# A change to a kernel

A Trainium2 kernel in raw Bass. Each change is traced through the code before it is run; then its result is given, and at the end why.

## The inputs

From the reference program:

~~~python
kernel_name = 'mk_vit_tower_cls_d1_tok_img256_r4_bac19c'
~~~

The reference program's inputs, by name, type and shape:

~~~text
x: float32 [8, 64, 128, 64]
cls_tok: float32 [1, 1, 64]
L0_tok_W: float32 [64, 1152]
L0_attn_WQ: float32 [64, 64]
L0_attn_WK: float32 [64, 64]
L0_attn_WV: float32 [64, 64]
L0_ffn_Wr: float32 [64, 8]
L0_ffn_br: float32 [8]
L0_ffn_W1: float32 [8, 64, 64]
L0_ffn_b1: float32 [8, 64]
L0_ffn_g1: float32 [8, 64]
L0_ffn_be1: float32 [8, 64]
L0_ffn_m1: float32 [8, 64]
L0_ffn_v1: float32 [8, 64]
L0_ffn_W2: float32 [8, 64, 64]
L0_ffn_b2: float32 [8, 64]
L0_ffn_g2: float32 [8, 64]
L0_ffn_be2: float32 [8, 64]
L0_ffn_m2: float32 [8, 64]
L0_ffn_v2: float32 [8, 64]
L0_ffn_Wo: float32 [8, 64, 64]
L0_ffn_bo: float32 [8, 64]
~~~

## The kernel

This version passes the check below. Parts that the changes do not touch are left out, as marked.

~~~python
from contextlib import ExitStack
import numpy as np
import concourse.bass as bass
from concourse import mybir
F32 = mybir.dt.float32
F32R = mybir.dt.float32r
ALU = mybir.AluOpType
ACT = mybir.ActivationFunctionType
AX = mybir.AxisListType.X
NB, C, T, V = 8, 64, 128, 64
D = 64
NTOK = 16
PATCH = 16
STEP = 8
S = V * NTOK
# ... lines 16 to 20 left out
NEXP, NPAIR = 8, 4
CH = 512
QG = 4
SCALE = 1.0 / np.sqrt(D)
# ... lines 25 to 36 left out
def tower(nc, x, cls_tok, tok_W, WQ, WK, WV, Wr, br, W1, b1, g1, be1, m1, v1,
# ... lines 38 to 45 left out
    with ctx:
        XW = sb("XW", [128, NPAIR * (S + 128)])
        X1 = sb("X1", [128, 4096])
        X = [x_[:, 0:4096].rearrange("p (j r v) -> p j r v", j=16, r=4) for x_ in (XW, X1)]
        WB = XW[:, 0:4096].rearrange("p (e s) -> p e s", e=NEXP)
        Z = sb("Z", [128, S])
# ... lines 52 to 58 left out
        bo2 = sb("bo2", [64, 2, D])
# ... lines 60 to 67 left out
        PT = [sb(f"PT{g}", [128, 4 * (g + 1), CH]) for g in range(2)]
        UT = sb("UT", [128, CH])
# ... lines 70 to 73 left out
        E2T = sb("E2T", [128, NB, CH])
        h1 = [h_.rearrange("p (c a s) -> p c a s", c=2, a=NPAIR)
              for h_ in (sb("h1", [128, 2 * NPAIR * CH])[:, :], X1[:, :])]
# ... lines 77 to 93 left out
        W1f = sb("W1f", [128, NEXP * D])
        W2f = sb("W2f", [128, NPAIR, D])
        Wof = sb("Wof", [128, NEXP, D])
        c2sel = sb("c2sel", [64, NEXP * 24])
# ... lines 98 to 104 left out
        s1, c1 = bn_s[:, 0, :], bn_c[:, 0, :]
# ... lines 106 to 129 left out
        dgs, s2B = Hs[:, 0:CH], Hs[:, CH:CH + NPAIR * D]
# ... lines 131 to 134 left out
        wT = EPs[:, 0:CH]
        wTc = EPs[0:NEXP, CH:CH + 128]
        e2tok = e232[:, :, :].rearrange("p (i c) d -> p c i d", c=2)
        O32 = [xc, xc2]
        t2 = [[PT[1][:, e, :] for e in range(NEXP)],
              [(EPs[:, CH * e:CH * e + CH] if e < 4 else t2b[:, e - 4, :]) for e in range(NEXP)]]
        yT = [UT, Z[:, 0:CH]]
        Sp = [pb(f"Sp{i}", [128, 2 * CH]) for i in range(2)]
# ... lines 143 to 152 stand in the diff
        ld_xa = [sem(f"ld_xa{q}") for q in range(2)]
        eye2_done, turn_low, turn_high, turn_pad, wodd_ready, wevn_ready, odd_done = (
            sem(n) for n in "eye2_done turn_low turn_high turn_pad wodd_ready wevn_ready odd_done".split())
        y_ready, z_done, zt_ready, h_done = (
            sem(n) for n in "y_ready z_done zt_ready h_done".split())
# ... lines 158 to 163 left out
        s_ready, negm_done, exp_done, tri_done, p_done, pt_ready, pt_done = (
            sem(n) for n in "s_ready negm_done exp_done tri_done p_done pt_ready pt_done".split())
# ... lines 166 to 172 left out
        e2_done, facc_done, e2t_ready, e2t_done = (
            sem(n) for n in "e2_done facc_done e2t_ready e2t_done".split())
        passed_pool, passed_dve, passed_pe = (
            sem(n) for n in "passed_pool passed_dve passed_pe".split())
        l1_ready, h1_done, l2_ready, t_done = (
            sem(n) for n in "l1_ready h1_done l2_ready t_done".split())
        l3_ready, y_done, ysum_done, tr_ready, o_done, hw_done = (
            sem(n) for n in "l3_ready y_done ysum_done tr_ready o_done hw_done".split())
        oc_done = sem("oc_done")
        st_out = [sem(f"st_out{i}") for i in range(2)]
        once = {
            "pool_steps": """const_set const_set const_set const_set ag_z gwp_z bo_z wr_z u0_z pick_made pick_made pick_made c_var c_rstd bn_var bn_m bn_rstd bn_scale bn_ms bn_shift
                bn_c2z bn_diag bn_w2
                k_h1 k_h2 t_pvs k_var k_rstd t_varA t_rstdA t_varB t_rstdB c_t""".split(),
            "act_steps": """c_sq a_copied a_copied a_copied a_copied bn_Tc c_e0Tc
# ... lines 188 to 197 stand in the diff
        def nth(step, n):
            engine, = (steps for steps in once.values() if step in steps)
            return [0, *(place + 1 for place, name in enumerate(engine) if name == step)][max(n, 0)]
        def up_to_last(batches):
            return min(batches, NB) if isinstance(batches, int) else batches
        def at(value):
            return max(value, 0) if isinstance(value, int) else value
# ... lines 205 to 215 left out
        def l2_bank(b, p):
            if (b, p) == (0, 1):
                return yP[0]
# ... lines 219 to 223 left out
        def _(sp):
# ... lines 225 to 228 left out
            def load_first(b):
                src = x[b, :, :, :].rearrange("c (j h r) v -> c j h (r v)", h=2, r=4)
                for js, done in ((slice(0, 9), ld_xa[b]), (slice(9, 16), ld_x[b])):
# ... lines 232 to 243 left out
            for half in range(2):
                sp.dma_start(W1f[64 * half:64 * half + 64, :].rearrange("p (e h) -> p e h", e=NEXP),
                               W1.rearrange("e d h -> d e h")).then_inc(ld_ffn, 16)
            for half in range(2):
                sp.dma_start(W2f[64 * half:64 * half + 64, :, :],
                               W2.rearrange("(a s) h k -> s h a k", s=2)[half, :, :, :]).then_inc(ld_ffn, 16)
            sp.dma_start(Wof[0:64, :, :], Wo.rearrange("e h k -> h e k")).then_inc(ld_ffn, 16)
            for s in range(2):
                sp.dma_start(Wof[64:128, 1 - s:NEXP:2, :], Wo.rearrange("(a s) h k -> s h a k", s=2)[s, :, :, :]).then_inc(ld_ffn, 16)
            sp.wait_ge(pool_steps, nth("wr_z", 1))
            for c in range(2):
                sp.dma_start(WrB[64 * c:64 * c + 64, NEXP * c:NEXP * c + NEXP], Wr).then_inc(ld_ffn, 16)
            for c in range(2):
                sp.dma_start(bo2[NEXP * c:NEXP * c + NEXP, c, :], bo).then_inc(ld_ffn, 16)
            sp.dma_start(brB[:, :], br.rearrange("(a e) -> a e", a=1).to_broadcast([128, NEXP])).then_inc(ld_ffn, 16)
# ... lines 259 to 275 left out
        def _(pool):
# ... lines 277 to 283 left out
            pool.memset(bo2[:, :, :], 0.0).then_inc(pool_steps, 1)
# ... lines 285 to 383 left out
            def body(b, q, first=False, last=False, after_pairs=False):
                late, end = 1 if first else 0, 1 if last else 0
# ... lines 386 to 434 left out
            for name, half in (("A", slice(0, QG)), ("B", slice(QG, NT))):
                pool.wait_ge(dve_steps, nth("t_ss" + name, 1))
                pool.tensor_scalar(st2[:, 2, half], st2[:, 1, half], 1.0 / D, EPS_LN, ALU.mult, ALU.add).then_inc(pool_steps, 1)
                pool.wait_ge(pool_steps, nth("t_var" + name, 1))
                pool.tensor_tensor(st2[:, 3, half], st2[:, 2, half], cst[:, 8:8 + QG], ALU.pow).then_inc(pool_steps, 1)
            def resid(b, c):
                hb = Hb(b, QG * c, QG)
                pool.tensor_tensor(hb, hb, wob[:, QG * c:QG * c + QG, :], ALU.add).then_inc(hw_done, 1)
# ... lines 443 to 446 left out
            pool.tensor_tensor(h2c[:, :], h2c[:, :], wob[0:8, NT, :], ALU.add).then_inc(hw_done, 1)
# ... lines 448 to 451 left out
        def _(act):
            def copy(dst, src):
                return act.activation(dst, src, ACT.Copy)
# ... lines 455 to 461 left out
            copy(sumO[:, 0:4, :], Sp[0][:, 0:4 * D].rearrange("p (r d) -> p r d", d=D)).then_inc(odd_done, 1)
            copy(sumO[64:128, 4, :], Sp[0][64:128, 4 * D:5 * D]).then_inc(odd_done, 1)
            act.wait_ge(dve_steps, nth("c_cent", 1))
            act.activation(e0B[:, :], c1B[:, :], ACT.Square).then_inc(act_steps, 1)
            act.wait_ge(pe_steps, nth("a_ready", 1))
            for i in range(2):
                copy(A32[:, i, :], M1[:, 0:D]).then_inc(act_steps, 1)
            copy(AT32[:, :], M1[0:64, D:2 * D]).then_inc(act_steps, 1)
            copy(WVT[:, :], M1[:, 2 * D:3 * D]).then_inc(act_steps, 1)
            def z_copy(b):
                act.wait_ge(y_ready, at(b + 1))
                act.wait_ge(zt_ready, at(b))
                copy(Zv, M0[:, :].rearrange("p (n v) -> p v n", n=NTOK)).then_inc(z_done, 1)
            def h_copy(b):
                act.wait_ge(zt_ready, at(b + 1))
                copy(Hb(b).rearrange("p (c i) d -> p c i d", c=2), M0[:, :].rearrange("p (i c d) -> p c i d", c=2, d=D))\
                    .then_inc(h_done, 1)
# ... lines 479 to 481 left out
            def et_copy(b, q, bank=M1):
                act.wait_ge(et_ready, at(b + 1))
                copy(eT[q][:, :], bank[:, 0:CH]).then_inc(et_done, 1)
            def sr_copy(b, q, place_=PTp[1][:, 384:384 + 2 * NT]):
                act.wait_ge(sr_ready, at(b + 1))
                act.wait_ge(a0_done, at(2 * (b - 1)))
                act.activation(sr[q][:, :, :], place_.rearrange("p (t s) -> p t s", s=2), ACT.Copy,
                               scale=-SCALE).then_inc(sr_done, 1)
            def g_copies(b, q):
                act.wait_ge(g_ready, at(b + 1))
                copy(G[q][:, 0:CH], PTp[0][:, :]).then_inc(g0_done, 1)
                copy(G[q][:, CH:S], PTp[1][:, :]).then_inc(g1_done, 1)
            def g_copy(b, q, first=False):
                act.wait_ge(g_ready, at(b + 1))
                if first:
                    copy(G[q][:, 0:CH], M1[:, :]).then_inc(g0_done, 1)
                copy(G[q][:, CH:S], PTp[0][:, :]).then_inc(g1_done, 1)
                if not first:
                    copy(G[q][:, 0:CH], M1[:, :]).then_inc(g0_done, 1)
            def expo(b, q, t):
                act.wait_ge(negm_done, at(8 * b + t + 1))
                act.wait_ge(p_done, at(8 * b + t - 1))
                n = 128 * t
                act.activation(EP[:, t % 2, n:n + 128], W4[t % 4][:, n:n + 128], ACT.Exp, bias=negm[q][:, t:t + 1],
                               scale=-1.0).then_inc(exp_done, 1)
                if t > 0:
                    act.activation(EP[:, t % 2, 0:n], W4[t % 4][:, 0:n], ACT.Exp, bias=negm[q][:, t:t + 1],
                                   scale=-1.0).then_inc(left_done, 1)
            def pt_copy(b, t):
                for i, k0, n in chunks(t):
# ... lines 512 to 515 left out
                    copy(PT[g][:, k0:k0 + n, 128 * tq:128 * tq + 128],
                         PTp[i % 2][:, 0:128 * n].rearrange("p (k q) -> p k q", q=128)).then_inc(pt_done, 1)
            def u_copy(b, g):
                act.wait_ge(u_ready, at(2 * b + g + 1))
                act.wait_ge(o_ready, at(2 * b + g - 1))
                if g == 0:
                    act.wait_ge(pool_steps, nth("u0_z", 1))
                    copy(U2[0][0:64, :], M1[0:64, :]).then_inc(u_done, 1)
                    copy(U2[0][64:128, 128:CH], M1[64:128, 128:CH]).then_inc(u_done, 1)
                else:
                    copy(U2[1][:, :], M1[:, :]).then_inc(u_done, 1)
# ... lines 527 to 530 left out
                act.wait_ge(n2_cent, at(b + 1))
                act.wait_ge(e2t_ready, at(b))
                act.activation(e232[:, :, :], xc2[:, :, :], ACT.Square).then_inc(n2_sq, 1)
# ... lines 534 to 542 stand in the diff
            h_copy(0)
            act.wait_ge(pe_steps, nth("c_e0T", 1))
            copy(e0T[:, :], M1[0:64, 3 * D:3 * D + 128]).then_inc(act_steps, 1)
            ln1_sq(0, 0)
            act.wait_ge(pe_steps, nth("bn_rows", 1))
            copy(s2B, Q0[:, 0:NPAIR * D]).then_inc(act_steps, 1)
            act.wait_ge(pool_steps, nth("bn_c2z", 1))
            for s, c2 in enumerate((Q0, Q1)):
                act.activation(negc2[0:64, s:NEXP:2], c2[0:64, 256:260], ACT.Copy, scale=-1.0).then_inc(act_steps, 1)
                act.activation(negc2[64:128, 1 - s:NEXP:2], c2[64:128, 256:260], ACT.Copy, scale=-1.0).then_inc(act_steps, 1)
            for s, c2 in enumerate((Q0[0:64, 256:260], Q1[0:64, 256:260])):
                copy(c2sel[:, 25 * s + 8::50], c2).then_inc(act_steps, 1)
            et_copy(0, 0)
            g_copy(0, 0, first=True)
            act.wait_ge(pe_steps, nth("c_vec", 1))
            act.wait_ge(pool_steps, nth("ag_z", 1))
            for c in range(2):
                copy(agT[64 * c:64 * c + 64, 2 * c:2 * c + 2], Q0[64 * c:64 * c + 64, 384:386]).then_inc(act_steps, 1)
            copy(ag[:, :, :], Q0[:, 0:2 * D].rearrange("p (a d) -> p a d", a=2)).then_inc(act_steps, 1)
            copy(v0B[:, :], Q0[:, 2 * D:3 * D]).then_inc(act_steps, 1)
# ... lines 563 to 565 left out
            def pairs(b, q):
# ... lines 567 to 575 left out
                et_copy(b + 1, 1 - q, Sp[0])
# ... lines 577 to 588 left out
                pt_copy(b, 6)
                expo(b + 1, 1 - q, 0)
                pt_copy(b, 7)
# ... lines 592 to 597 stand in the diff
                    if t > 0:
# ... lines 599 to 604 stand in the diff
                        et_copy(b + 1, 1 - q)
                    if t == 4 + late and not last:
                        g_copy(b + 1, 1 - q)
                    if t == 7 and y_next:
                        z_copy(b + 2)
                    if t == 0 and after_pairs:
# ... lines 611 to 615 left out
                    if t == 7 and y_next:
# ... lines 617 to 619 left out
                    if t == late and not last and not after_pairs:
                        ln1_sq(b + 1, 1 - q)
                    if not first:
# ... lines 623 to 634 stand in the diff
                        if t == 7 and last:
                            class_exp(b, 1)
                            e2t_copy(b - 1, M0)
                        elif t == 7:
                            e2t_copy(b - 1, M1)
                    if t == 5:
# ... lines 641 to 659 stand in the diff
            ln1_sq(2, 0)
            with act.Fori(0, NB // 2 - 2) as j:
                pairs(2 * j + 1, 1)
                pairs(2 * j + 2, 0)
            pairs(NB - 3, 1)
            body(NB - 2, 0, y_next=False, after_pairs=True)
            body(NB - 1, 1, last=True, y_next=False)
# ... lines 667 to 670 left out
            act.wait_ge(pe_steps, nth("t_u46", 1))
            act.wait_ge(o_ready, 2 * NB - 2)
            copy(UT[:, 0:3 * 128], M1[:, 0:3 * 128]).then_inc(act_steps, 1)
            pt_copy(b, NT - 1)
            last_sq("A", slice(0, QG))
            act.wait_ge(pe_steps, nth("t_u7", 1))
            copy(UT[:, 3 * 128:CH], M0[:, 0:128]).then_inc(act_steps, 1)
            h1_half(0, 3, 0)
            act.wait_ge(pe_steps, nth("k_eT", 1))
            copy(e2cT[:, :], PTp[0][0:64, 128:136]).then_inc(act_steps, 1)
            copy(f64[:, :], PTp[0][0:64, 144:272]).then_inc(act_steps, 1)
            last_sq("B", slice(QG, NT))
            h1_half(0, 3, 1)
            h1_pair(1, 0)
            h1_pair(1, 1)
            e2t_copy(b, M1)
            h1_pair(1, 2)
            act.wait_ge(dve_steps, nth("q_sub", 1))
            act.activation(gl9[:, :, :], gl9[:, :, :], ACT.Exp).then_inc(act_steps, 1)
            h1_pair(1, 3)
            act.wait_ge(pe_steps, nth("q_wT", 1))
            copy(wT[:, 0:256], M0[:, 0:256]).then_inc(act_steps, 1)
# ... lines 693 to 703 stand in the diff
            h1_pair(2, 1)
            for b in range(1, NB):
                y_copy(b - 1)
                for n in range(6 + 4 * b, min(10 + 4 * b, NPAIR * NB)):
                    h1_pair(n // NPAIR, n % NPAIR)
            y_copy(NB - 1)
        @block.vector
        def _(dve):
            dve.wait_ge(ld_first, 32)
            dve.tensor_tensor(eye2[:, :], ident[:, 0:D], ident[:, D:2 * D], ALU.add).then_inc(eye2_done, 1)
# ... lines 714 to 722 left out
            dve.tensor_scalar(c1B[:, :], c0B[:, :], st[:, 0, 0:1], None, ALU.add).then_inc(dve_steps, 1)
            dve.wait_ge(wevn_ready, 1)
            dve.wait_ge(odd_done, 2)
            sumE = Sp[0][:, CH:CH + 5 * D].rearrange("p (r d) -> p r d", d=D)
            dve.tensor_tensor(Wef[:, 0:4, 0, :], sumE[:, 0:4, :], sumO[:, 0:4, :], ALU.add).then_inc(dve_steps, 1)
# ... lines 728 to 733 left out
            def ln1_centre(b):
                dve.wait_ge(h_done, at(b + 1))
# ... lines 736 to 740 left out
                dve.tensor_tensor(xc[:, :, :], Hb(b), bc(st[:, 0, :], D), ALU.add).then_inc(n1_cent, 1)
# ... lines 742 to 754 left out
            def smax(b, q, t):
                dve.wait_ge(s_ready, at(8 * b + t + 1))
                dve.wait_ge(pt_ready, at(NCH * (b - 1) + 2 * t + 6 if t < 4 else NCH * b + t - 3))
                dve.tensor_scalar(W4[t % 4], Sp[t % 2][:, :], -SCALE, sr[q][:, place(t), 0:1], ALU.mult, ALU.min,
                                  accum_out=negm[q][:, t:t + 1]).then_inc(negm_done, 1)
            def mask(b, q, t):
# ... lines 761 to 764 left out
                dve.scalar_tensor_tensor(out=W4[t % 4][:, 0:n], in0=W4[t % 4][:, 0:n], scalar=0.0, in1=EP[:, t % 2, 0:n],
                                         op0=ALU.not_equal, op1=ALU.mult,
                                         accum_out=rsum[q][:, t:t + 1]).then_inc(p_done, 1)
            def class_arg(b, q, g):
                ts = slice(QG * g, QG * g + QG)
                dve.wait_ge(negm_done, at(8 * b + 4 * g + 4))
                dve.scalar_tensor_tensor(out=pz[:, 0, :], in0=sr[q][:, g:NT:2, 0], scalar=-1.0, in1=negm[q][:, ts],
                                         op0=ALU.mult, op1=ALU.add).then_inc(p0_arg, 1)
            def p0_rest(b, q, g):
# ... lines 774 to 778 left out
                dve.wait_ge(p_done, at(8 * b + 4 * g + 4))
                dve.scalar_tensor_tensor(out=pz[:, 3, :], in0=rsum[q][:, ts], scalar=EPS_SUM, in1=pz[:, 2, :],
                                         op0=ALU.add, op1=ALU.add).then_inc(tot_done, 1)
# ... lines 782 to 791 left out
            def ln2_centre(b):
# ... lines 793 to 798 left out
                dve.tensor_tensor(xc2[:, :, :], Hb(b), bc(st2[:, 0, :], D), ALU.add).then_inc(n2_cent, 1)
# ... lines 800 to 812 left out
            def class_max():
                dve.wait_ge(pe_steps, nth("k_r0T", 1))
                dve.tensor_reduce(clsS[:, 0:1], M0[0:8, 0:128], AX, ALU.min).then_inc(dve_steps, 1)
                dve.wait_ge(dve_steps, nth("k_max", 1))
                dve.tensor_scalar(clsS[:, 1:2], w00[0:8, 0:1], -SCALE, clsS[:, 0:1], ALU.mult, ALU.min).then_inc(dve_steps, 1)
                dve.wait_ge(dve_steps, nth("k_max2", 1))
                dve.scalar_tensor_tensor(out=clsS[:, 2:3], in0=w00[0:8, 0:1], scalar=SCALE, in1=clsS[:, 1:2],
                                         op0=ALU.mult, op1=ALU.add).then_inc(dve_steps, 1)
            def class_weight():
# ... lines 822 to 824 left out
                dve.wait_ge(dve_steps, nth("k_p0", 1))
                dve.tensor_scalar(clsS[:, 5:6], clsS[:, 4:5], EPS_SUM, None, ALU.add).then_inc(dve_steps, 1)
                dve.wait_ge(dve_steps, nth("k_tot", 1))
                dve.reciprocal(clsS[:, 5:6], clsS[:, 5:6]).then_inc(dve_steps, 1)
                dve.wait_ge(dve_steps, nth("k_rc", 1))
                dve.tensor_tensor(clsS[:, 6:7], clsS[:, 4:5], clsS[:, 5:6], ALU.mult).then_inc(dve_steps, 1)
            def class_centre():
                dve.wait_ge(pool_steps, nth("k_h2", 1))
                dve.reduce_sum(clsS[:, 7:8], h2c[:, :], AX).then_inc(dve_steps, 1)
                dve.wait_ge(dve_steps, nth("k_sum", 1))
                dve.tensor_scalar(clsS[:, 8:9], clsS[:, 7:8], -1.0 / D, None, ALU.mult).then_inc(dve_steps, 1)
                dve.wait_ge(dve_steps, nth("k_mean", 1))
                dve.tensor_scalar(ccx[:, :], h2c[:, :], clsS[:, 8:9], None, ALU.add).then_inc(dve_steps, 1)
# ... lines 838 to 870 left out
            def body(b, q, first=False, last=False, y_next=True, after_pairs=False):
                late, end = 1 if first else 0, 1 if last else 0
                for t in range(NT):
                    if t < NT - 1 and not (t == 0 and after_pairs):
# ... lines 875 to 877 left out
                    if not (t < 2 and after_pairs):
# ... lines 879 to 881 left out
                    if not last:
                        if t == late and not after_pairs:
                            ln1_centre(b + 1)
                        if t == (0 if after_pairs else 1 + late):
# ... lines 886 to 890 left out
                    if not first:
# ... lines 892 to 895 left out
                        if t == 2 + end:
                            o_norm(b - 1, 1)
                        if t == 3 + end:
                            ln2_centre(b - 1)
                        if t == 5 and not last:
                            ln2_ss(b - 1)
                    if t == 4:
# ... lines 903 to 912 stand in the diff
                        ln2_e(b - 1)
                    if last:
# ... lines 915 to 937 left out
            body(NB - 2, 0, y_next=False, after_pairs=True)
            body(NB - 1, 1, last=True, y_next=False)
            b = NB - 1
            p0_rest(b, 1, 1)
            def last_centre(name, half):
                dve.tensor_scalar(st2[:, 0, half], st2[:, 0, half], -1.0 / D, None, ALU.mult).then_inc(dve_steps, 1)
                dve.wait_ge(dve_steps, nth("t_mean" + name, 1))
                dve.tensor_tensor(xc2[:, half, :], Hb(b, half.start, QG), bc(st2[:, 0, half], D), ALU.add).then_inc(dve_steps, 1)
# ... lines 946 to 948 left out
            def last_add(t, o):
                dve.scalar_tensor_tensor(out=H[:, b, D * t:D * t + D], in0=o, scalar=pz[:, 3, t - QG:t - QG + 1],
                                         in1=H[:, b, D * t:D * t + D], op0=ALU.mult, op1=ALU.add,
# ... lines 952 to 961 left out
            dve.wait_ge(pe_steps, nth("t_o46", 1))
# ... lines 963 to 967 left out
            dve.wait_ge(pe_steps, nth("t_o7", 1))
# ... lines 969 to 972 left out
            dve.wait_ge(e2t_done, NB - 1)
            dve.wait_ge(facc_done, NB - 1)
            dve.tensor_tensor(facc[:, 0, :], facc[:, 0, :], E2T[:, b - 1, :], ALU.add).then_inc(facc_done, 1)
            dve.wait_ge(e2t_ready, NB - 1)
            last_e(0, A).then_inc(dve_steps, 1)
            dve.wait_ge(pe_steps, nth("c_l1", 1))
            dve.tensor_tensor(h1c[:, :, :], PTp[1][:, 352:384].rearrange("p (a n) -> p a n", n=8), bc(s1, 8), ALU.mult).then_inc(dve_steps, 1)
            dve.wait_ge(dve_steps, nth("c_hs", 1))
            dve.tensor_tensor(h1c[:, :, :], h1c[:, :, :], bc(c1, 8), ALU.add).then_inc(dve_steps, 1)
# ... lines 982 to 984 left out
            dve.wait_ge(pe_steps, nth("q_lf", 1))
            dve.scalar_tensor_tensor(out=gl9[:, :, :], in0=M0[:, 0:72].rearrange("p (t e) -> p t e", e=NEXP), scalar=1.0 / NB,
                                     in1=bct(brB[:, :], 9), op0=ALU.mult, op1=ALU.add).then_inc(dve_steps, 1)
            dve.wait_ge(pe_steps, nth("q_lg", 1))
            dve.wait_ge(dve_steps, nth("q_lga", 1))
            dve.scalar_tensor_tensor(out=gl9[:, 0:NT, :], in0=M0[:, 0:64].rearrange("p (t e) -> p t e", e=NEXP),
                                     scalar=1.0 / NB, in1=gl9[:, 0:NT, :], op0=ALU.mult, op1=ALU.add).then_inc(dve_steps, 1)
# ... lines 992 to 995 left out
            dve.wait_ge(pe_steps, nth("c_l2", 1))
# ... lines 997 to 1051 left out
        def _(pe):
            ON = dict(start=True, stop=True)
# ... lines 1054 to 1074 left out
            def y_part(b, n, j0):
# ... lines 1076 to 1080 left out
                for c in range(2):
                    vs = slice(32 * c, 32 * c + 32)
                    rows = slice(64 * c, 64 * c + 64)
# ... lines 1084 to 1122 left out
            def g_pair(b, q, late=0):
                pe.wait_ge(et_done, at(b + 1))
                pe.wait_ge(pt_done, at(NCH * (b - 1) + 3 + 2 * late))
                for c in range(2):
                    rows = slice(64 * c, 64 * c + 64)
# ... lines 1128 to 1140 left out
            def g_quarters(b, q):
# ... lines 1142 to 1144 left out
                for s in range(2):
                    for c in range(2):
                        rows = slice(64 * c, 64 * c + 64)
# ... lines 1148 to 1154 left out
            def score(b, q, t):
# ... lines 1156 to 1161 left out
                for s in range(2):
                    for c in range(2):
                        rows = slice(64 * c, 64 * c + 64)
# ... lines 1165 to 1197 left out
            def u_group(b, q, g, lo=0, hi=None, paired=False):
# ... lines 1199 to 1205 left out
                elif lo == 0:
# ... lines 1207 to 1210 left out
                    else:
                        pe.wait_ge(e2t_done, at(b))
# ... lines 1213 to 1225 left out
            def e2_turn(b, bank, paired=False):
                pe.wait_ge(e2_done, at(b + 1))
                if paired:
                    pe.wait_ge(negm_done, at(8 * (b + 2) + 1))
# ... lines 1230 to 1237 left out
            for row in (0, 64):
                pe.matmul(M1[row:row + 64, 0:D], qkv[:, 0, :], qkv[:, 1, :], **ON)
                ins = pe.matmul(M1[row:row + 64, 2 * D:3 * D], qkv[:, 2, :], ident[0:64, 0:64], **ON)
# ... lines 1241 to 1253 left out
            for s in range(2):
                pe.matmul(Q0[64 * s:64 * s + 64, 0:NPAIR * D], onesf[:, 0:64],
                          dgs.rearrange("p (a n) -> p a n", a=NPAIR)[:, :, 64 * s:64 * s + 64], **ON)
            for c in range(2):
                for s in range(2):
                    rows = slice(64 * s, 64 * s + 64)
                    ins = pe.matmul((Q0, Q1)[s][64 * c:64 * c + 64, 256:260], ident[rows, rows], bn_c[rows, 1, :], **ON)
# ... lines 1261 to 1267 left out
            for c in range(2):
                pe.matmul(Q0[64 * c:64 * c + 64, 384:385], AT32[:, :], e0T[:, 0:1], **ON)
            pe.matmul(Q0[:, 385:386], A32[0:64, :, :], e0T[:, 0:1], **ON)
            pe.matmul(Q0[:, 0:D], e0T[:, :], AT32[:, :], **ON)
            pe.matmul(Q0[:, D:2 * D], e0T[:, :], A32[0:64, 0, :], **ON)
            pe.matmul(Q0[:, 2 * D:3 * D], e0T[:, :], WVT[0:64, :], **ON).then_inc(pe_steps, 1)
            score(0, 0, 0)
            pe.wait_ge(act_steps, nth("c_ag", 2))
            sr_turn(0, 0)
            pe.wait_ge(act_steps, nth("c_vecc", 2))
# ... lines 1278 to 1303 stand in the diff
                    if t < NT - 2:
                        score(b, q, t + 2)
                    if t == 0 and first:
# ... lines 1307 to 1312 left out
                        if t >= NT - 2:
                            score(b + 1, 1 - q, t - (NT - 2))
                    if t == 1 and last:
# ... lines 1316 to 1327 stand in the diff
                        for n in ((), (0, 1) if first else (1,), (2, 3), (4,), (5,), (6,), (7,), ())[t]:
                            y_piece(b + 2, q, n)
                        if t == 7:
                            z_turn(b + 2)
                    if t == 3 + late and not last:
                        g_pair(b + 1, 1 - q, late)
                    if t == 4 + late:
# ... lines 1335 to 1355 stand in the diff
                        pe.wait_ge(h1_done, 2)
                        pe.transpose(M0[0:8, 0:128], r0min[:, :], ident[:, :]).then_inc(pe_steps, 1)
            def pairs(b, q, y_more=True):
# ... lines 1359 to 1387 left out
                p_turn(b, 7, paired=True)
                e2_turn(b - 1, Sp[0], paired=True)
# ... lines 1390 to 1395 stand in the diff
            y_piece(3, 1, 1)
            with pe.Fori(0, NB // 2 - 2) as j:
                pairs(2 * j + 1, 1)
                pairs(2 * j + 2, 0)
            pairs(NB - 3, 1, y_more=False)
            body(NB - 2, 0, y_next=False)
# ... lines 1402 to 1423 stand in the diff
                elif b == 0 and p == 1:
                    pe.wait_ge(dve_steps, nth("q_wbc", 1))
# ... lines 1426 to 1429 left out
                if (b, p) == (NB - 2, 3):
                    pe.wait_ge(h1_done, 8 * (NB - 1) + 6)
                pe.wait_ge(h1_done, at(8 * b + 2 * p + 2))
                for c in range(2):
                    for s in range(2):
                        rows = slice(64 * s, 64 * s + 64)
                        half = 64 * (1 - s if c else s)
                        ins = pe.matmul(l2_bank(b, p)[c][half:half + 64, :], W2f[rows, p, :], h1[b % 2][rows, c, p, :], **ON)
                        if s == 1:
                            ins.then_inc(l2_ready, 1)
            def layer3(b, j):
# ... lines 1441 to 1445 left out
                elif j == 0:
                    pe.wait_ge(h1_done, 8 * NB)
# ... lines 1448 to 1454 stand in the diff
                for c in range(2):
                    for h in range(2):
                        rows = slice(64 * h, 64 * h + 64)
                        ins = pe.matmul(yP[b // (NB - 1)][h][64 * c:64 * c + 64, :], Wof[rows, 2 * j + c, :], t2[b % 2][2 * j + c][rows, :],
                                        start=(j == 0), stop=(j == NPAIR - 1), skip_group_check=True)
                ins.then_inc(l3_ready, 1)
            def turn_out(b):
                if b < NB - 1:
                    pe.wait_ge(ysum_done, at(b + 1))
                else:
                    pe.wait_ge(y_done, at(b + 1))
                for i in range(QG):
                    ins = pe.transpose(yP[b // (NB - 1)][0][:, 128 * i:128 * i + 128], yT[b % 2][:, 128 * i:128 * i + 128], ident[:, :])
                ins.then_inc(tr_ready, 1)
            def weight_rows(i):
                if i < 2:
                    pe.wait_ge(h1_done, 14 + 2 * i)
                else:
                    pe.wait_ge(act_steps, nth("q_bcc", i - 1))
                for r in range(2):
                    rows = slice(64 * r, 64 * r + 64)
                    ins = pe.matmul(L1p[i % 2][r], pick[rows, i, :, :], wT[rows, :], **ON)
                ins.then_inc(pe_steps, 1)
            pe.wait_ge(act_steps, nth("t_u46c", 1))
            for i in range(3):
                ins = pe.matmul(M1[:, D * i:D * i + D], UT[:, 128 * i:128 * i + 128], WVT[:, :], **ON)
            ins.then_inc(pe_steps, 1)
            pe.wait_ge(pt_done, NCH * NB)
            pe.wait_ge(e2t_done, NB - 1)
            u_last(3, 3, M0, 0)
            layer1(0, 3)
            pe.wait_ge(dve_steps, nth("k_e2", 1))
            pe.transpose(PTp[0][0:64, 128:136], e2c[:, :], ident[0:8, 0:8])
            pe.matmul(PTp[0][0:64, 144:272], e2c[:, :], onesf[0:8, 0:128], **ON).then_inc(pe_steps, 1)
            pe.wait_ge(act_steps, nth("t_u7c", 1))
            pe.matmul(M0[:, 128:128 + D], UT[:, 3 * 128:CH], WVT[:, :], **ON).then_inc(pe_steps, 1)
            layer1(1, 0)
# ... lines 1492 to 1500 left out
            pe.matmul(M0[:, 64:72], f64[:, :], WrB[0:64, 0:NEXP], **ON).then_inc(pe_steps, 1)
            e2_turn(b, M1)
            layer1(1, 2)
            pe.wait_ge(e2t_done, at(NB))
# ... lines 1505 to 1509 left out
            for p in range(NPAIR):
                for s in range(2):
                    rows = slice(64 * s, 64 * s + 64)
# ... lines 1513 to 1520 left out
            pe.transpose(M0[0:NEXP, 256:384], gw9[:, NT, :], ident[:, :]).then_inc(pe_steps, 1)
# ... lines 1522 to 1527 left out
            pe.matmul(M1[:, 0:D], wTc[:, :], bo2[0:NEXP, 0, :], **ON).then_inc(pe_steps, 1)
# ... lines 1529 to 1588 left out
~~~

## The check

Each version is built for the chip and then run in the instruction-level simulator with its race detector on. The run must end, and the outputs must be finite and agree with the reference within bounds. A version can fail by a data race, a semaphore race, a deadlock, NaN or inf, wrong values, a read of memory that it has not written, or a refusal by the build. The simulator fills memory that was never written with NaN and refuses most reads of bytes that still belong to an earlier tile.

## Change 1, to the kernel above

~~~diff
--- before.py
+++ after.py
@@ -143,10 +143,10 @@
         PTp = [pb(f"PTp{i}", [128, CH]) for i in range(2)]
         MM = pb("MM", [128, 2 * CH])
         M0, M1 = MM[:, 0:CH], MM[:, CH:2 * CH]
-        L1p = [[Sp[i][:, CH * c:CH * c + CH] for c in range(2)] for i in range(2)]
+        L1p = [[Sp[i][:, CH * c:CH * c + CH] for c in range(2)] for i in (1, 0)]
         L2p = [[PTp[0][:, :], PTp[1][:, :]], L1p[0]]
         yP = [[M0, M1], L1p[1]]
-        Q0, Q1 = L1p[1]
+        Q0, Q1 = Sp[1][:, 0:CH], Sp[1][:, CH:2 * CH]
         ld_first, ld_w0, ld_w, ld_ffn, ld_bn, st_cls = (
             sem(n) for n in "ld_first ld_w0 ld_w ld_ffn ld_bn st_cls".split())
         ld_x = [sem(f"ld_x{q}") for q in range(2)]
@@ -188,10 +188,10 @@
                 bn_row bn_neg bn_neg bn_neg bn_neg bn_c2 bn_c2 c_ag c_ag c_vecc c_vecc
                 k_exp k_sq t_u46c t_sqA t_u7c k_eTc q_cmc t_sqB q_exp q_wTa q_wTc q_bcc q_bcc q_bcc q_bcc c_y""".split(),
             "dve_steps": """c_sum c_mean c_cent wef_done wef_done wef_done c_ss c_e0 c_w00p c_w00
-                bn_bo k_max k_max2 k_neg k_p0 k_tot k_rc k_a0 k_sum k_mean k_cent bn_bo k_ss
+                bn_bo bn_bo k_max k_max2 k_neg k_p0 k_tot k_rc k_a0 k_sum k_mean k_cent k_ss
                 t_sumA t_meanA t_centA t_h46 t_h46 t_h46 t_ssA k_e2 t_h7 t_meanB t_centB t_ssB t_e c_hs c_ha c_h1
                 q_lga q_lgb q_mx q_sub c_m c_m q_sum q_rc q_w q_w q_wc q_wTd q_wbc""".split(),
-            "pe_steps": """a_ready bn_T c_e0T bn_rows c_vec q_bo k_r0T q_bo t_u46 t_o46 t_u7 k_eT t_o7 c_l1 q_lf q_lg c_l2
+            "pe_steps": """a_ready bn_T c_e0T bn_rows c_vec q_bo k_r0T t_u46 t_o46 t_u7 k_eT t_o7 c_l1 q_lf q_lg c_l2
                 q_wT q_bc q_wb q_bc q_bc q_bc c_l3 c_tr""".split(),
         }
         pool_steps, act_steps, dve_steps, pe_steps = (sem(engine) for engine in once)
@@ -534,9 +534,9 @@
             def e2t_copy(b, bank):
                 act.wait_ge(e2t_ready, at(b + 1))
                 copy(E2T[:, bass.ds(b, 1), :], bank[:, 0:CH].unsqueeze(1)).then_inc(e2t_done, 1)
-            def h1_first(p, c):
-                act.wait_ge(l1_ready, 2 * p + c + 1)
-                act.activation(h1[0][:, c, p, :], M0, ACT.Relu, bias=c1[:, p:p + 1], scale=s1[:, p:p + 1]).then_inc(h1_done, 1)
+            def h1_first(c):
+                act.wait_ge(l1_ready, c + 1)
+                act.activation(h1[0][:, c, 0, :], M0, ACT.Relu, bias=c1[:, 0:1], scale=s1[:, 0:1]).then_inc(h1_done, 1)
             z_copy(0)
             act.wait_ge(pe_steps, nth("bn_T", 1))
             copy(bn[:, :, :, :], M1[:, 320:360].rearrange("p (n l a) -> p n l a", n=5, l=2)).then_inc(act_steps, 1)
@@ -592,6 +592,14 @@
                 expo(b + 1, 1 - q, 1)
                 e2t_copy(b - 1, Sp[0])
                 ln1_sq(b + 2, q)
+            def h1_half(b, p, c):
+                act.wait_ge(l1_ready, at(8 * b + 2 * p + c + 1))
+                act.wait_ge(l2_ready, at(8 * (b - 1) + 2 * p - 6))
+                act.activation(h1[b % 2][:, c, p, :], L1p[p % 2][c], ACT.Relu, bias=c1[:, p:p + 1],
+                               scale=s1[:, p:p + 1]).then_inc(h1_done, 1)
+            def h1_pair(b, p):
+                h1_half(b, p, 0)
+                h1_half(b, p, 1)
             def body(b, q, first=False, last=False, y_next=True, after_pairs=False):
                 late, end = 1 if first else 0, 1 if last else 0
                 for t in range(NT):
@@ -599,6 +607,8 @@
                         pt_copy(b, t - 1)
                     elif not first and not after_pairs:
                         pt_copy(b - 1, NT - 1)
+                    if t == 6 and last:
+                        h1_half(0, 1, 1)
                     if t == 5 + late and not last:
                         sr_copy(b + 1, 1 - q)
                     if t == 3 + late and not last:
@@ -623,12 +633,12 @@
                         if t == 1:
                             class_exp(b - 1, 1)
                             u_copy(b - 1, 1)
-                        if t == 3 and not y_next:
-                            h1_first(end, 0)
+                        if t == 3 and not y_next and not last:
+                            h1_first(0)
                         if t == 4 + end:
                             ln2_sq(b - 1)
-                        if t == 4 and not y_next:
-                            h1_first(end, 1)
+                        if t == 4 and not y_next and not last:
+                            h1_first(1)
                         if t == 6 and last:
                             act.wait_ge(dve_steps, nth("k_cent", 1))
                             act.activation(e2c[:, :], ccx[:, :], ACT.Square).then_inc(act_steps, 1)
@@ -641,19 +651,14 @@
                         class_exp(b, 0)
                     if t == 5 + late:
                         u_copy(b, 0)
-                    if t in (5, 6) and last:
-                        h1_first(2, t - 5)
+                    if t == 5 and last:
+                        h1_half(0, 1, 0)
+                    if t == 6 and last:
+                        h1_half(0, 2, 0)
+                        h1_half(0, 2, 1)
                     if t == 3 and last:
                         act.wait_ge(dve_steps, nth("k_neg", 1))
                         act.activation(clsS[:, 3:4], clsS[:, 2:3], ACT.Exp).then_inc(act_steps, 1)
-            def h1_half(b, p, c):
-                act.wait_ge(l1_ready, at(8 * b + 2 * p + c + 1))
-                act.wait_ge(l2_ready, at(8 * (b - 1) + 2 * p - 6))
-                act.activation(h1[b % 2][:, c, p, :], L1p[p % 2][c], ACT.Relu, bias=c1[:, p:p + 1],
-                               scale=s1[:, p:p + 1]).then_inc(h1_done, 1)
-            def h1_pair(b, p):
-                h1_half(b, p, 0)
-                h1_half(b, p, 1)
             body(0, 0, first=True)
             pt_copy(0, NT - 1)
             expo(1, 1, 1)
@@ -693,11 +698,11 @@
             copy(wTc[:, :], M0[0:NEXP, 256:384]).then_inc(act_steps, 1)
             for i in range(NPAIR):
                 act.wait_ge(pe_steps, nth("q_bc", i + 1))
-                copy(WB[:, 2 * i:2 * i + 2, :], Sp[i % 2][:, :].rearrange("p (e s) -> p e s", e=2)).then_inc(act_steps, 1)
+                copy(WB[:, 2 * i:2 * i + 2, :], Sp[1 - i % 2][:, :].rearrange("p (e s) -> p e s", e=2)).then_inc(act_steps, 1)
             def y_copy(b):
                 act.wait_ge(l3_ready, at(4 * b + 4))
                 act.wait_ge(tr_ready, at(b - 1))
-                copy(yT[b % 2][:, :], Q0 if b == NB - 1 else M1).then_inc(y_done, 1)
+                copy(yT[b % 2][:, :], yP[1][0] if b == NB - 1 else M1).then_inc(y_done, 1)
             act.wait_ge(pe_steps, nth("c_l3", 1))
             copy(yTc[:, :], M1[0:64, 128:136]).then_inc(act_steps, 1)
             h1_pair(2, 0)
@@ -903,10 +908,11 @@
                         class_arg(b, q, 0)
                     if t == 5:
                         p0_rest(b, q, 0)
-                    if t == 6 and not y_next:
-                        dve.wait_ge(pe_steps, nth("q_bo", 1 + end))
-                        dve.tensor_tensor(bo2[0:2 * NEXP, end, :], M1[0:2 * NEXP, 4 * D:5 * D], bo2[0:2 * NEXP, end, :],
-                                          ALU.add).then_inc(dve_steps, 1)
+                    if t == 0 and after_pairs:
+                        dve.wait_ge(pe_steps, nth("q_bo", 1))
+                        for c in range(2):
+                            dve.tensor_tensor(bo2[0:2 * NEXP, c, :], M0[0:2 * NEXP, D * c:D * c + D], bo2[0:2 * NEXP, c, :],
+                                              ALU.add).then_inc(dve_steps, 1)
                     if t == 6 + late:
                         o_norm(b, 0)
                     if t == 6 and not first:
@@ -1278,26 +1284,42 @@
             score(0, 0, 1)
             for n in range(4, 8):
                 y_part(1, n, 8)
-            def bias_rows(c):
+            def bias_rows():
                 pe.wait_ge(ld_ffn, 16 * 12)
-                for e in range(NEXP):
-                    k = 24 * e + 8 - 8 * c
-                    ins = pe.matmul(M1[0:2 * NEXP, 4 * D:5 * D], c2sel[:, k:k + 16], Wof[0:64, e, :],
-                                    start=(e == 0), stop=(e == NEXP - 1))
+                pe.wait_ge(h_done, NB)
+                for c in range(2):
+                    for e in range(NEXP):
+                        k = 24 * e + 8 - 8 * c
+                        ins = pe.matmul(M0[0:2 * NEXP, D * c:D * c + D], c2sel[:, k:k + 16], Wof[0:64, e, :],
+                                        start=(e == 0), stop=(e == NEXP - 1))
                 ins.then_inc(pe_steps, 1)
-            def layer1_first(p, c):
-                if p == 0 and c == 0:
-                    pe.wait_ge(ld_ffn, 16 * 12)
+            def layer1_first(c):
+                if c == 0:
                     pe.wait_ge(e2t_done, 1)
-                    pe.wait_ge(h_done, NB)
+                    pe.wait_ge(dve_steps, nth("bn_bo", 2))
                 else:
-                    pe.wait_ge(h1_done, 2 * p + c)
-                if p == 1 and c == 0:
-                    pe.wait_ge(dve_steps, nth("k_max", 1))
+                    pe.wait_ge(h1_done, 1)
                 rows = slice(64 * c, 64 * c + 64)
                 for s in range(2):
-                    ins = pe.matmul(M0[64 * s:64 * s + 64, :], W1f[rows, 128 * p + 64 * s:128 * p + 64 * s + 64], E2T[rows, 0, :], **ON)
+                    ins = pe.matmul(M0[64 * s:64 * s + 64, :], W1f[rows, 64 * s:64 * s + 64], E2T[rows, 0, :], **ON)
                 ins.then_inc(l1_ready, 1)
+            def layer1(b, p):
+                pe.wait_ge(e2t_done, at(b + 1))
+                if b == 0 and p < 3:
+                    pe.wait_ge(negm_done, 8 * NB - 2 + p)
+                if (b, p) == (2, 0):
+                    pe.wait_ge(act_steps, nth("q_bcc", 3))
+                if (b, p) == (2, 1):
+                    pe.wait_ge(act_steps, nth("q_bcc", 4))
+                if b > 0 or p == 3:
+                    pe.wait_ge(h1_done, at(8 * b + 2 * p - 2))
+                for s in range(2):
+                    for c in range(2):
+                        rows = slice(64 * c, 64 * c + 64)
+                        ins = pe.matmul(L1p[p % 2][c][64 * s:64 * s + 64, :], W1f[rows, 128 * p + 64 * s:128 * p + 64 * s + 64],
+                                        E2T[rows, b, :], **ON)
+                        if s == 1:
+                            ins.then_inc(l1_ready, 1)
             def body(b, q, first=False, last=False, y_next=True):
                 late, end = 1 if first else 0, 1 if last else 0
                 for t in range(NT):
@@ -1316,12 +1338,16 @@
                         u_group(b - 1, 1 - q, 1, QG)
                     if t == 0 and y_next and not first:
                         y_piece(b + 2, q, 0)
+                    if t == 6 and last:
+                        layer1(0, 2)
                     p_turn(b, t, late)
                     if not first:
                         if t == 0:
                             u_group(b - 1, 1 - q, 1, 0, QG if last else 2 * QG)
                         if t == 1 + end:
                             o_group(b - 1, 1)
+                    if t == 5 and last:
+                        layer1(0, 1)
                     if t == 5 + late:
                         o_group(b, 0)
                     if y_next:
@@ -1335,21 +1361,14 @@
                         u_group(b, q, 0)
                     if t == 7 and not first and not last:
                         pe.wait_ge(ot_done, at(2 * b + 1))
-                        if not y_next:
-                            pe.wait_ge(dve_steps, nth("bn_bo", 1))
                         e2_turn(b - 1, M1)
-                    if t in (2, 3) and not y_next:
-                        layer1_first(end, t - 2)
-                    if t == 5 and not y_next:
-                        bias_rows(end)
-                    if t in (4, 5) and last:
-                        layer1_first(2, t - 4)
+                    if t in (2, 3) and not y_next and not last:
+                        layer1_first(t - 2)
                     if t == 6 and last:
-                        pe.wait_ge(h1_done, 6)
+                        pe.wait_ge(dve_steps, nth("k_max", 1))
                         e2_turn(b - 1, M0)
                         pe.wait_ge(pt_done, NCH * b + 10)
                         pe.wait_ge(ot_done, 2 * b + 1)
-                        pe.wait_ge(dve_steps, nth("bn_bo", 2))
                         u_last(0, 2, M1, 0)
                     if t == 1 and last:
                         pe.wait_ge(r0_done, at(NB))
@@ -1390,6 +1409,8 @@
                 if y_more:
                     y_piece(b + 3, 1 - q, 0)
                     y_piece(b + 3, 1 - q, 1)
+                else:
+                    bias_rows()
                 pe.wait_ge(e2t_done, at(b))
             body(0, 0, first=True)
             y_piece(3, 1, 0)
@@ -1402,22 +1423,6 @@
             body(NB - 1, 1, last=True, y_next=False)
             b = NB - 1
             pe.wait_ge(pool_steps, nth("bn_w2", 1))
-            def layer1(b, p):
-                pe.wait_ge(e2t_done, at(b + 1))
-                if b == 0 and p < 2:
-                    pe.wait_ge(p_done, at(8 * NB - 1 + p))
-                if (b, p) == (2, 0):
-                    pe.wait_ge(act_steps, nth("q_bcc", 3))
-                if (b, p) == (2, 1):
-                    pe.wait_ge(act_steps, nth("q_bcc", 4))
-                pe.wait_ge(h1_done, at(8 * b + 2 * p - 2))
-                for s in range(2):
-                    for c in range(2):
-                        rows = slice(64 * c, 64 * c + 64)
-                        ins = pe.matmul(L1p[p % 2][c][64 * s:64 * s + 64, :], W1f[rows, 128 * p + 64 * s:128 * p + 64 * s + 64],
-                                        E2T[rows, b, :], **ON)
-                        if s == 1:
-                            ins.then_inc(l1_ready, 1)
             def layer2(b, p):
                 if b == 0 and p == 0:
                     pe.wait_ge(dve_steps, nth("c_m", 2))
@@ -1448,7 +1453,7 @@
                 pe.wait_ge(t_done, at(8 * b + 2 * j + 2))
                 if b == NB - 1:
                     for c in range(2):
-                        ins = pe.matmul(Q0[64 * c:64 * c + 64, :], Wof[:, 2 * j + c, :], t2[b % 2][2 * j + c],
+                        ins = pe.matmul(yP[1][0][64 * c:64 * c + 64, :], Wof[:, 2 * j + c, :], t2[b % 2][2 * j + c],
                                         start=(j == 0), stop=(j == NPAIR - 1), skip_group_check=True)
                     ins.then_inc(l3_ready, 1)
                     return
~~~

### Trace

1. Hunks in order.
- Bank map: `L1p[0]` becomes `Sp[1]` and `L1p[1]` becomes `Sp[0]`. `L2p[1]` follows to `Sp[1]` and `yP[1]` to `Sp[0]`. `Q0, Q1` stay in `Sp[1]`.
- Step lists: both `bn_bo` sit before `k_max`; one `q_bo` sits before `k_r0T`.
- ACT: `h1_first(c)` covers only p=0. `h1_half` and `h1_pair` move up. The last body calls h1_half (0,1,0) at t=5, then (0,1,1), (0,2,0), (0,2,1) at t=6. The WB copy reads `Sp[1 - i % 2]`; `y_copy` reads `yP[1][0]`.
- DVE: both bo2 adds happen at t=0 of the after_pairs body, from M0.
- PE: `bias_rows()` writes M0 at the end of `pairs(NB-3)`. `layer1_first(c)` covers only p=0. `layer1(0,1)` follows p_turn 5 and `layer1(0,2)` precedes p_turn 6. Several waits go. `layer3` for b=7 writes `yP[1][0]`.

2. Step counters. On PE the order is a_ready, bn_T, c_e0T, bn_rows, c_vec, then `bias_rows` (one increment, after both c), then the transpose in body 7. So q_bo is 6 and k_r0T is 7, as listed. `pairs` inside the Fori keeps `y_more=True`, so bias_rows runs once. On DVE, `t == 0 and after_pairs` holds only for body(6), with two increments, and k_max comes in body(7). That agrees with `bn_bo bn_bo k_max`. The old second bn_bo, between k_cent and k_ss, is gone from both code and list.

3. Are the operands of bias_rows ready that early? `ld_ffn` gets W1f 2, W2f 2, Wof 3, WrB 2, bo2 2, brB 1: 12 DMAs, and `pe.wait_ge(ld_ffn, 16 * 12)` needs all of them. c2sel is written by ACT steps bn_c2, before c_vecc in ACT's order; PE passed `act_steps, nth("c_vecc", 2)` in the prologue. bo2 is covered for DVE through q_bo. Ready.

4. Is M0 free at bias_rows? M0 carries y, z and h turns. `pe.wait_ge(h_done, NB)` demands eight h_copy completions, the last being batch 7, the final reader of that chain. Can PE get stuck there? ACT's pairs(5) ends in `ln1_sq(b + 2, q)`, the square for batch 7, which needs the centre of batch 7, and `ln1_centre` waits `h_done >= 8`. So h_copy(7) belongs earlier in ACT's order than the end of pairs(5). The bodies of z_turn and PE's pairs are left out; with y_more the same place issues y_piece for the next batch, so z_turn(7) stands before it. ACT's `e2t_copy(b - 1, Sp[0])` needs `e2_turn(b - 1, Sp[0], paired=True)`, printed before bias_rows. No cycle shows.

5. Two groups in one bank: c=0 runs e=0..7 to completion, then c=1 starts in columns 64..127. The Trainium skill's PSUM page says that a starting matmul clears bits and not data over the bank. The c=0 sums are finished, so they survive. The DVE add reads one PSUM operand [16,64] and one SBUF operand, both from partition 0, which is legal.

6. M0 afterwards. DVE reads it after q_bo 1. `layer1_first(0)` waits `bn_bo, 2` before overwriting. `layer1_first(1)` waits `h1_done, 1`; h1_first(0) is ACT's first increment. Nothing printed writes M0 at t=0 or 1 of body(6): u_group's bank is M1 by u_copy. The O bank of o_group is in left-out lines. The body-7 transpose waits `h1_done, 2`, so both h1_first reads are over. `e2_turn(b - 1, M0)` now waits k_max, the DVE read of M0[0:8]. The removed `h1_done, 6` guarded layer1 data that no longer lives in M0. `u_last(3, 3, M0, 0)` waits e2t_done 7, the copy of batch 6 out of M0.

7. layer1(0,1), b=0, p=1: bank Sp[0]. Wait is `negm_done >= 64 - 2 + 1 = 63`. smax gives 8*7+t+1, so 63 is t=6, which reads `Sp[6 % 2]` = Sp[0]. Score 7 goes to Sp[1]. Score 6 was issued at PE t=4, before this point. Nothing later scores into Sp[0], since `t < NT - 2` ends at t=5 with score 7 and the last body has no next batch. Free.

8. layer1(0,2): bank `L1p[0]` = Sp[1]. Wait is 64, the t=7 smax reading Sp[1]; score 7 was issued at PE t=5. Is the parity the reason for the remap? Yes: under the old map p=1 would have met Sp[1] with only t=6 read. The new map agrees with the waits.

9. Readers of those banks. l1_ready after layer1_first is 2; layer1(0,1) makes 3, 4 and layer1(0,2) makes 5, 6. h1_half(0,1,0) waits 3, (0,1,1) waits 4, then 5 and 6. PE order is s0c0, s0c1, s1c0 with inc, s1c1 with inc. After 3, ACT reads bank c=0 while PE writes only bank c=1. Matmuls complete in program order by the Trainium skill's TensorE page. h1_done becomes 3, 4, 5, 6. layer1(0,3) on Sp[0] waits `2*3-2 = 4`: both (0,1) reads done. layer1(1,0) on Sp[1] waits 6: both (0,2) reads done. The tail then gives (0,3) 7, 8 as before.

10. Deadlock around t=5 and 6. PE t=5: p_turn 5, then needs negm 63, DVE's smax of 6. With smax one tile ahead, that precedes mask 5. ACT at the end of t=5 blocks on l1_ready 3. p_turn 5 needs PTp freed by pt_copy 4, at the head of ACT t=5, and p_done for tile 5, whose exponential precedes h1_half: `expo(1,1,1)` after body(0) shows ACT runs one tile ahead. PE t=6 needs negm 64: smax 7 waits `pt_ready >= 84 + 4`, turns 0..3, long done. DVE's o_norm(b,0) at t=6 needs o_group(b,0), printed after layer1(0,1); its u_copy precedes h1_half in ACT t=5. Should smax 7 stand after o_norm, PE still reaches o_group at t=5 first. ACT t=6 waits `k_cent`; class_centre hangs on Pool's k_h2, and some of its placement is left out, but that wait stood there already. The pt_copy of 5 at ACT t=6 precedes the h1_half calls, so p_turn 6 is not starved. No cycle.

11. Tail map. weight_rows(i) writes `L1p[i%2]`: i=0 in Sp[1], i=1 in Sp[0]; the copy reads `Sp[1 - i % 2]`, the same banks. Its waits 14 and 16 are the (1,2) and (1,3) reads of L1p[0] and L1p[1], unaffected by naming. layer1(2,0) and (2,1) wait q_bcc 3 and 4, for i=2 and i=3. layer3 at b=7 writes `yP[1][0]` = Sp[0] columns 0..511 after h1_done 64; y_copy reads the same, and turn_out writes it after y_done. Left-out output readers are not judged; a stale Q0 there would be a fault, though every printed use is renamed.

12. Removed waits and W1f: layer1(0,1) and (0,2) now precede the PE wait for bn_w2. That step names W2 and layer1 reads W1f only, loaded by step 3. E2T batch 0 is ordered by `e2t_done, at(b+1)`. s1 and c1 were used by h1_first in body(6) already.

13. Weighing: no fault emerges. The riskiest new access is layer1(0,2) writing Sp[1] while the last score was there, closed by `pe.wait_ge(negm_done, 8 * NB - 2 + p)` at 64. The M0 reuse by bias_rows is closed by h_done 8 and bn_bo 2. Residual risk lies in left-out lines naming the swapped banks. The forecast is a pass.

Verdict before the run: it passes the check (chance of passing: 86 in 100).

### Result

The version passed the check. It also gave the right result on a Trainium2 chip.

## Why change 1 passed

A near version failed with a data race:

~~~text
PsumBankConflict: PSUM bank conflict (core 0): Activation READ(Sp0) and the earlier PE WRITE(Sp0) both use PSUM bank 0, partitions 0-31, and nothing orders them: the earlier instruction is PE instruction #111 and engine Activation is only synchronized with PE instructions through #110.
Prior Instruction I-2958 :  PE Matmult out=[dt.float32@Sp0_set:[[1024, 64], [1, 512]]] in=[dt.float32@eT0_set:[[512, 64], [1, 512]], dt.float32@G0_set:[[1024, 64], [1, 64]]] start_tensor_calc=True stop_tensor_calc=True tile_size=(64, 64) tile_position=(0, 0) 
[cut]
~~~

From that version to this one:

~~~diff
--- before.py
+++ after.py
@@ -147,5 +147,5 @@
         L2p = [[PTp[0][:, :], PTp[1][:, :]], L1p[0]]
         yP = [[M0, M1], L1p[1]]
-        Q0, Q1 = L1p[1]
+        Q0, Q1 = Sp[1][:, 0:CH], Sp[1][:, CH:2 * CH]
         ld_first, ld_w0, ld_w, ld_ffn, ld_bn, st_cls = (
             sem(n) for n in "ld_first ld_w0 ld_w ld_ffn ld_bn st_cls".split())
@@ -703,5 +703,5 @@
                 act.wait_ge(l3_ready, at(4 * b + 4))
                 act.wait_ge(tr_ready, at(b - 1))
-                copy(yT[b % 2][:, :], Q0 if b == NB - 1 else M1).then_inc(y_done, 1)
+                copy(yT[b % 2][:, :], yP[1][0] if b == NB - 1 else M1).then_inc(y_done, 1)
             act.wait_ge(pe_steps, nth("c_l3", 1))
             copy(yTc[:, :], M1[0:64, 128:136]).then_inc(act_steps, 1)
@@ -1454,5 +1454,5 @@
                 if b == NB - 1:
                     for c in range(2):
-                        ins = pe.matmul(Q0[64 * c:64 * c + 64, :], Wof[:, 2 * j + c, :], t2[b % 2][2 * j + c],
+                        ins = pe.matmul(yP[1][0][64 * c:64 * c + 64, :], Wof[:, 2 * j + c, :], t2[b % 2][2 * j + c],
                                         start=(j == 0), stop=(j == NPAIR - 1), skip_group_check=True)
                     ins.then_inc(l3_ready, 1)
~~~

The remap puts `L1p[1]` in `Sp[0]`. The prologue is where that could most easily break. PE writes `Q0` up to the c_vec increment and then issues `score(0, 0, 0)` with no printed wait on ACT's copies in between (part of `score` is left out). In `smax`, tile t reads `Sp[t % 2]`, so that score fills `Sp[0]`. ACT's last wait on PE before these copies from `Q0` is for `nth("c_vec", 1)`; the wait after it is for Pool's `ag_z`.

`Q0, Q1 = Sp[1][:, 0:CH], Sp[1][:, CH:2 * CH]` keeps those reads in the other tensor. The score that follows in `Sp[1]`, `score(0, 0, 1)`, stands after `pe.wait_ge(act_steps, nth("c_vecc", 2))`, which covers all four copies.

The near version kept `Q0, Q1 = L1p[1]`, now `Sp[0]`. Its message names a PE matmul from eT0 and G0 into Sp0, instruction #111, against an Activation read synchronized only through #110. The read is likely the first agT copy, `Q0[64 * c:64 * c + 64, 384:386]` at c = 0. The deciding rule is the message's: two engines using one PSUM bank and quadrant must be ordered. The Trainium skill's PSUM page says the same.

The other two hunks name layer 3's last bank `yP[1][0]`, so it stays in `Sp[0]` once `Q0` no longer aliases it.

The trace in hindsight. Steps 7 to 9 decided the forecast: negm_done 63 and 64 release `Sp[0]` and `Sp[1]`, and the h1_done waits of 4 and 6 protect them afterwards. The gap is the prologue: step 1 notes that `Q0, Q1` stay in `Sp[1]`, but no later step asks what `score(0, 0, 0)` would do to them otherwise, the very fault of the near version. Steps 4, 6, 10 and 11 leaned on left-out lines: the z turns, o_group's bank, the smax and class_centre placement, the output readers. The 84 in step 10 needs NCH = 12, whose definition is not printed. The pass settles those doubts for the simulator, and the chip gave the right result.

To carry over. When a change swaps the PSUM banks behind an alias, follow every other name built on that alias, the prologue's included, and check each read against the next matmul into the new bank.
